# Three-layer compressed interaction network over pairwise products of 32 features

A Trainium2 kernel in raw Bass, and a series of changes to it. Each change is traced through the code, then its result is given.

The kernel handles 2048 samples as 128 chunks of 16 samples (512 columns), with buffers up to four deep and one looped section between unrolled ends. The sync queue copies the input twice into the DRAM tensor `x_rows` and loads each chunk from it as `x4`, the rotated windows `xrot`, and `xq`. The scalar engine puts `x4` into PSUM and applies ReLU and rounding; the vector engine forms the products; gpsimd and vector form the low halves `prodl`; the tensor engine contracts them in plain or three-pass split form. A prologue doubles, rotates and transposes the weights in buffers that the main loop later reuses (`prod0`, `prod1`, `direct`, `sums`). Hand-written semaphore counts order every crossing between engines.

## The reference

~~~python
import numpy as np
import jax
import jax.numpy as jnp
def _softmax(x, axis=-1):
    return jax.nn.softmax(x, axis=axis)
def _gelu(x):
    return jax.nn.gelu(x, approximate=True)
def _silu(x):
    return jax.nn.silu(x)
def _sigmoid(x):
    return jax.nn.sigmoid(x)
def _layernorm(x, axis=-1, eps=1e-05):
    m = jnp.mean(x, axis=axis, keepdims=True)
    v = jnp.var(x, axis=axis, keepdims=True)
    return (x - m) / jnp.sqrt(v + eps)
def _scatter_add(tgt, idx, src, axis=0):
    return tgt.at[idx].add(src)
def _segment_sum(src, seg, n):
    return jax.ops.segment_sum(src, seg, n)
kernel_name = 'mk_rec_standalone_d1_rec_r8_42b6b2'
def setup_inputs(seed: int=0):
    np.random.seed(seed)
    _w = jnp.asarray
    def _rec_inputs():
        import jax
        import jax.numpy as jnp
        _rk = jax.random.key(seed)
        r_x = -0.000520686 + 1.00062 * jax.random.normal(jax.random.fold_in(_rk, 1), (2048, 32, 32), jnp.float32)
        return r_x
    r_x = _rec_inputs()
    def _L0_rec_setup():
        import jax, jax.numpy as jnp
        import numpy as np
        def _cin(x, Ws, bs):
            B, F, D = x.shape
            h = x
            directs = []
            n_layers = len(Ws)
            for i, (W, b) in enumerate(zip(Ws, bs)):
                O = W.shape[0]
                H = h.shape[1]
                z = jnp.einsum('bhd,bmd,ohm->bod', h, x, W.reshape(O, H, F))
                z = jax.nn.relu(z + b[None, :, None])
                if i < n_layers - 1:
                    half = O // 2
                    h, direct = (z[:, :half, :], z[:, half:, :])
                else:
                    direct = z
                directs.append(direct)
            out = jnp.concatenate(directs, axis=1)
            return jnp.sum(out, axis=-1)
        key = jax.random.key(seed)
        ks = jax.random.split(key, 4)
        B, F, D = (256, 32, 32)
        x = jax.random.normal(ks[0], (B, F, D), dtype=jnp.float32)
        W0 = jax.random.normal(ks[1], (128, 32 * F), dtype=jnp.float32) * 0.05
        W1 = jax.random.normal(ks[2], (128, 64 * F), dtype=jnp.float32) * 0.05
        W2 = jax.random.normal(ks[3], (1, 64 * F), dtype=jnp.float32) * 0.05
        return {'x': x, 'W0': W0, 'b0': jnp.zeros((128,), jnp.float32), 'W1': W1, 'b1': jnp.zeros((128,), jnp.float32), 'W2': W2, 'b2': jnp.zeros((1,), jnp.float32)}
    _L0_rec_all = _L0_rec_setup()
    _L0_rec_in = {k: v for k, v in _L0_rec_all.items() if k in ('W0', 'b0', 'W1', 'b1', 'W2', 'b2')}
    del _L0_rec_all
    return {'r_x': r_x, 'L0_rec_W0': _L0_rec_in['W0'], 'L0_rec_b0': _L0_rec_in['b0'], 'L0_rec_W1': _L0_rec_in['W1'], 'L0_rec_b1': _L0_rec_in['b1'], 'L0_rec_W2': _L0_rec_in['W2'], 'L0_rec_b2': _L0_rec_in['b2']}
def reference(r_x, L0_rec_W0, L0_rec_b0, L0_rec_W1, L0_rec_b1, L0_rec_W2, L0_rec_b2):
    import jax
    import jax.numpy as jnp
    def _L0_rec_ref(x, W0, b0, W1, b1, W2, b2):
        import jax, jax.numpy as jnp
        import numpy as np
        def _cin(x, Ws, bs):
            B, F, D = x.shape
            h = x
            directs = []
            n_layers = len(Ws)
            for i, (W, b) in enumerate(zip(Ws, bs)):
                O = W.shape[0]
                H = h.shape[1]
                z = jnp.einsum('bhd,bmd,ohm->bod', h, x, W.reshape(O, H, F))
                z = jax.nn.relu(z + b[None, :, None])
                if i < n_layers - 1:
                    half = O // 2
                    h, direct = (z[:, :half, :], z[:, half:, :])
                else:
                    direct = z
                directs.append(direct)
            out = jnp.concatenate(directs, axis=1)
            return jnp.sum(out, axis=-1)
        return _cin(x, (W0, W1, W2), (b0, b1, b2))
    y = _L0_rec_ref(r_x, L0_rec_W0, L0_rec_b0, L0_rec_W1, L0_rec_b1, L0_rec_W2, L0_rec_b2)
    return y
_drawn_inputs = setup_inputs
def setup_inputs(seed=0):
    import zlib
    import numpy as np
    out = dict(_drawn_inputs(seed))
    spreads = {'L0_rec_b0': (0.0, 0.1), 'L0_rec_b1': (0.0, 0.1)}
    factors = {}
    for name, (base, spread) in spreads.items():
        noise = np.random.default_rng([zlib.crc32(name.encode()), seed]).standard_normal(out[name].shape)
        drawn = base * np.exp(spread * noise) if base else spread * noise
        out[name] = jnp.asarray(drawn.astype(out[name].dtype))
    for name, factor in factors.items():
        out[name] = (out[name] * factor).astype(out[name].dtype)
    return out
~~~

## The kernel

This version passes the check below.

~~~python
from contextlib import ExitStack
import concourse.bass as bass
from concourse import mybir
F32 = mybir.dt.float32
F32R = mybir.dt.float32r
ALU = mybir.AluOpType
RELU = mybir.ActivationFunctionType.Relu
COPY = mybir.ActivationFunctionType.Copy
AX_X = mybir.AxisListType.X
P = 128
Q = 32
BUFS = 4
def cin_kernel(nc, r_x, W0, b0, W1, b1, W2, b2, out):
    B, F, D = r_x.shape
    O = W0.shape[0]
    H = O // 2
    C = 512
    CB = C // D
    NC = B // CB
    NT = F // 4
    T0 = 4
    CQ = C // 4
    UNITS = [(0, 0, 4, "pool"), (1, 0, 4, "pool"), (0, 4, 4, "dve"), (1, 4, 2, "pool"), (1, 6, 2, None)]
    NU = len(UNITS)
    NS = sum(how is not None for *_, how in UNITS)
    FIRST = [sum(u[2] for u in UNITS[:n]) for n in range(NU + 1)]
    NTS = FIRST[NS]
    MADE = [0, 2, 1, 3, 4]
    TAKEN = [0, 4, 2, 1, 3]
    def tiles(n):
        return slice(FIRST[n], FIRST[n + 1])
    def parts(n):
        return [slice(t, t + 2) for t in range(FIRST[n], FIRST[n + 1], 2)]
    assert F == Q and D == Q and O == P and NC % BUFS == 0 and NC > 2 * BUFS
    with ExitStack() as ctx:
        def sb(name, shape, dtype=F32):
            return ctx.enter_context(nc.sbuf_tensor(name, shape, dtype))
        def ps(name, shape):
            return ctx.enter_context(nc.psum_tensor(name, shape, F32))
        def sem(name):
            return ctx.enter_context(nc.semaphore(name))
        x4 = sb("x4", [P, 2, C])
        xrot = sb("xrot", [P, BUFS, NT, C])
        xq = sb("xq", [P, BUFS, CQ])
        prod0 = sb("prod0", [P, T0, C])
        prod0h = sb("prod0h", [Q, C])
        prod1 = sb("prod1", [P, 2 * NT, C])
        prodh = sb("prodh", [P, NTS, C], F32R)
        prodl = sb("prodl", [P, NTS, C], F32R)
        h2 = sb("h2", [P, 2, C // 2])
        direct = sb("direct", [P, BUFS, C])
        w1rot = direct[:, :, :].rearrange("p b n -> p (b n)").rearrange(
            "p (a r i) -> p a r i", a=2, i=F)
        v = sb("v", [P, 2, CQ])
        zlast = sb("zlast", [P, B // 4])
        sums = sb("sums", [P, B])
        prod1flat = prod1[:, :, :].rearrange("p t n -> p (t n)")
        w0raw = prod1flat[:, 0:F * F]
        w1raw = prod0[:, :, :].rearrange("p t n -> p (t n)")
        wdbl = prod1flat[:, F * F:F * F + 3 * F * (2 * F + 1)].rearrange("p (n k) -> p n k", n=3)
        outT = prod1flat[:, 0:B // P * (O + 1)].rearrange("p (g k o) -> p g k o", k=4, o=O + 1)
        w0rot = sums[:, 0:(F // 2 + 1) * F].rearrange("p (r i) -> p r i", i=F)
        w0T = sb("w0T", [P, T0, O])
        w0hT = sb("w0hT", [Q, O])
        w1T = sb("w1T", [P, 2 * NT - NTS, O])
        w1Th = sb("w1Th", [P, NTS, O], F32R)
        w1Tl = sb("w1Tl", [P, NTS, O], F32R)
        w2s = sb("w2s", [P, 2 * F])
        b0s = sb("b0s", [P, 1])
        b1s = sb("b1s", [P, 1])
        b2s = sb("b2s", [P, 1])
        ident = sb("ident", [P, P])
        qsel = sb("qsel", [P, 4])
        z0 = ps("z0", [P, C])
        z1 = [ps(f"z1_{i}", [P, C]) for i in range(2)]
        h1 = [[ps("ha_0", [P, C]), ps("ha_1", [P, C])], [ps("hb", [P, C])] * 2]
        xps = ps("xps", [P, C])
        uz = ps("uz", [P, C])
        u = uz[:, 0:CQ]
        zT = uz[:, CQ:CQ + 4]
        s_w0 = sem("w0_in")
        s_w1 = sem("w1_in")
        s_w = sem("small_weights_in")
        s_w1d = sem("w1_doubled")
        s_first = sem("chunk0_written")
        s_cst0 = sem("const_cleared")
        s_cst = sem("const_ready")
        s_prep = sem("weights_step")
        s_wrot = sem("weights_rotated")
        s_tr = sem("weights_transposed")
        s_trc = sem("weights_copied")
        s_wl = sem("weights_low")
        s_slab = sem("slab_written")
        s_x = [sem(f"x_ready{i}") for i in range(BUFS)]
        s_xps = sem("x_in_psum")
        s_p0 = sem("prod0_ready")
        s_p0h = sem("prod0h_ready")
        s_z0 = sem("z0_done")
        s_h = sem("h_ready")
        s_z0r = sem("z0_read")
        s_p1 = [sem(f"prod1_ready{n}") for n in range(NU)]
        s_hi = [sem(f"high_ready{n}") for n in range(NS)]
        s_lo = [sem(f"low_ready{n}") for n in range(NS)]
        s_used = [sem(f"prod1_used{n}") for n in range(NU)]
        s_h2 = sem("h2_ready")
        s_z1r = sem("z1_read")
        s_u = sem("u_done")
        s_v = sem("v_ready")
        s_zT = sem("zT_done")
        s_zl = sem("zlast_ready")
        s_sum = sem("sums_ready")
        s_ot = sem("out_transposed")
        s_otc = sem("out_copied")
        s_out = sem("out_written")
        xrows = nc.dram_tensor("x_rows", [2 * F, B * D], F32).ap()
        slab_in = r_x.rearrange("(s b) f d -> s f b d", b=BUFS * CB)
        def slab_rows(i):
            return xrows[:, bass.ds(i * BUFS * C, BUFS * C)].rearrange("f (b d) -> f b d", d=D)
        def windows(cols):
            (row, _), run = cols.ap
            return bass.AP(cols.tensor, cols.offset, [[row, F], [4 * row, NT], run])
        outd = out.rearrange("(g p k) o -> p g k o", p=P, k=4)
        block = ctx.enter_context(nc.Block())
        def chunks(eng, first, step):
            for c in range(first, BUFS):
                step(c, c)
            with eng.Fori(1, NC // BUFS - 1) as i:
                for k in range(BUFS):
                    step(i * BUFS + k, k)
            for c in range(NC - BUFS, NC):
                step(c, c % BUFS)
        def known(c):
            return isinstance(c, int)
        def wait_from(eng, s, c, first, per, value):
            if not known(c) or c >= first:
                eng.wait_ge(s, value)
        def doubled(n):
            return wdbl[:, n, 0:2 * F * F].rearrange("o (h m) -> o h m", m=2 * F)
        def rotated(n, count):
            return wdbl[:, n, :].rearrange("o (h r) -> o r h", r=2 * F + 1)[:, 0:count, :]
        def low_half(eng, part):
            return eng.tensor_tensor(prodl[:, part, :], prod1[:, part, :], prodh[:, part, :].bitcast(F32),
                                     ALU.subtract)
        LOWS = [len(parts(n)) if UNITS[n][3] == "pool" else 1 for n in range(NS)]
        @block.sync
        def _(sp):
            def copy_slab(i):
                for half in range(2):
                    sp.dma_start(slab_rows(i)[F * half:F * half + F], slab_in[i]).then_inc(s_slab, 16)
            def copy_samples(a, b, done):
                for half in range(2):
                    sp.dma_start(slab_rows(0)[F * half:F * half + F, a:b], slab_in[0][:, a:b]).then_inc(done, 16)
            def load(c, k):
                if not known(c) or c >= BUFS:
                    sp.wait_ge(s_v, c - BUFS + 1)
                if known(c) and 2 <= c < BUFS:
                    sp.wait_ge(s_xps, c - 1)
                cols = xrows[0:F, bass.ds(c * C, C)]
                sp.dma_start(x4[:, k % 2, :], cols.unsqueeze(0).broadcast_to([4, F, C])).then_inc(s_x[k], 16)
                for q in range(4):
                    sp.dma_start(xrot[Q * q:Q * q + Q, k, :, :],
                                 windows(xrows[q:q + F, bass.ds(c * C, C)])).then_inc(s_x[k], 16)
                for j in range(2):
                    sp.dma_start(xq[2 * Q * j:2 * Q * j + 2 * Q, k, :],
                                 cols.rearrange("f (a j n) -> j a f n", a=2, j=2)[j]).then_inc(s_x[k], 16)
            def slab(i, last=False):
                sp.wait_ge(s_slab, 32 * i + 32)
                if not last:
                    copy_slab(i + 1)
                for k in range(BUFS):
                    load(i * BUFS + k, k)
            copy_samples(0, CB, s_first)
            copy_samples(CB, BUFS * CB, s_slab)
            sp.wait_ge(s_first, 32)
            load(0, 0)
            sp.wait_ge(s_slab, 32)
            for k in range(1, BUFS):
                load(k, k)
            copy_slab(1)
            with sp.Fori(1, NC // BUFS - 1) as i:
                slab(i)
            slab(NC // BUFS - 1, last=True)
            sp.wait_ge(s_otc, 2)
            sp.dma_start(outd, outT[:, :, :, :]).then_inc(s_out, 16)
            sp.wait_ge(s_out, 16)
        XDMAS = 7
        @block.gpsimd
        def _(pool):
            nc.gpsimd.memset(w2s[:], 0.0).then_inc(s_cst, 1)
            nc.gpsimd.memset(ident[:], 0.0).then_inc(s_cst0, 1)
            nc.gpsimd.memset(qsel[:], 0.0).then_inc(s_cst0, 1)
            pool.wait_ge(s_cst0, 2)
            nc.gpsimd.affine_select(out=ident[:], in_=ident[:], compare_op=ALU.not_equal, fill=1.0, base=0,
                                    pattern=[[-1, P]], channel_multiplier=1).then_inc(s_cst, 1)
            for q in range(4):
                pool.wait_ge(s_cst, q + 2)
                nc.gpsimd.memset(qsel[Q * q:Q * q + Q, q:q + 1], 1.0).then_inc(s_cst, 1)
            pool.wait_ge(s_cst, 6)
            pool.wait_ge(s_w1, 16)
            for n in range(2):
                w1v = w1raw[:, F * F * n:F * F * (n + 1)].rearrange("o (h m) -> o h m", m=F)
                for r in range(2):
                    nc.gpsimd.tensor_copy(doubled(1 + n)[:, :, F * r:F * r + F], w1v).then_inc(s_w1d, 1)
            def step(c, k):
                for n in MADE:
                    if UNITS[n][3] == "pool":
                        for j, part in enumerate(parts(n)):
                            pool.wait_ge(s_hi[n], LOWS[n] * c + j + 1)
                            low_half(nc.gpsimd, part).then_inc(s_lo[n], 1)
            chunks(pool, 0, step)
        ORDER = [(ab, t0 + j) for ab, t0, count, _ in UNITS for j in range(count)]
        GROUPS = 2 * NT // 4
        SPLIT_OF = [max(0, min(4, NTS - 4 * g)) for g in range(GROUPS)]
        def z1_tiles(g, a, b):
            return z1[g % 2][:, P * a:P * b].rearrange("p (t o) -> p t o", o=O)
        @block.tensor
        def _(pe):
            pe.wait_ge(s_cst, 6)
            pe.wait_ge(s_wrot, 1)
            for t in range(T0):
                mm = nc.tensor.transpose(z1[0][:, P * t:P * t + P],
                                         w0rot[:, 4 * t:4 * t + 4, :].rearrange("o r i -> o (r i)"), ident[:])
            mm.then_inc(s_tr, 1)
            nc.tensor.transpose(z1[1][0:Q, 0:P], w0rot[:, F // 2, :], ident[:]).then_inc(s_tr, 1)
            pe.wait_ge(s_wrot, 2)
            for g in range(GROUPS):
                pe.wait_ge(s_trc, g + 1)
                if g >= 2:
                    pe.wait_ge(s_wl, g - 1)
                for j in range(4):
                    ab, t = ORDER[4 * g + j]
                    mm = nc.tensor.transpose(z1[g % 2][:, P * j:P * j + P],
                                             w1rot[:, ab, 4 * t:4 * t + 4, :].rearrange("o r i -> o (r i)"), ident[:])
                mm.then_inc(s_tr, 1)
            pe.wait_ge(s_trc, 2 + GROUPS)
            pe.wait_ge(s_wl, GROUPS)
            def layer0(c, k):
                if not known(c) or c >= 1:
                    pe.wait_ge(s_z0r, c)
                pe.wait_ge(s_p0, c + 1)
                for t in range(T0):
                    nc.tensor.matmul(z0[:, :], w0T[:, t, :], prod0[:, t, :], start=(t == 0), stop=False)
                pe.wait_ge(s_p0h, c + 1)
                nc.tensor.matmul(z0[:, :], w0hT[:, :], prod0h[:, :], start=False, stop=True).then_inc(s_z0, 1)
            def unit(z, n, first, last):
                for t in range(FIRST[n], FIRST[n + 1]):
                    if n < NS:
                        passes = ((w1Th[:, t, :], prodh[:, t, :]), (w1Th[:, t, :], prodl[:, t, :]),
                                  (w1Tl[:, t, :], prodh[:, t, :]))
                    else:
                        passes = ((w1T[:, t - NTS, :], prod1[:, t, :]),)
                    for m, (w, p) in enumerate(passes):
                        mm = nc.tensor.matmul(z, w, p, start=first and t == FIRST[n] and m == 0,
                                              stop=last and t == FIRST[n + 1] - 1 and m == len(passes) - 1)
                mm.then_inc(s_used[n], 1)
            def layer1(c, k):
                if not known(c) or c >= 2:
                    pe.wait_ge(s_z1r, c - 1)
                for m, n in enumerate(TAKEN):
                    pe.wait_ge(*((s_lo[n], LOWS[n] * (c + 1)) if n < NS else (s_p1[n], c + 1)))
                    unit(z1[k % 2][:, :], n, m == 0, m == NU - 1)
                    if m == 0 and (not known(c) or c >= 1):
                        layer2_u(c - 1, (k - 1) % BUFS)
            def layer2_u(c, k):
                pe.wait_ge(s_h2, c + 1)
                if not known(c) or c >= 1:
                    pe.wait_ge(s_zl, c)
                for j in range(2):
                    mm = nc.tensor.matmul(u[H * j:H * j + H, :], w2s[:, :], h2[:, k % 2, CQ * j:CQ * j + CQ],
                                          start=True, stop=True)
                mm.then_inc(s_u, 1)
            def layer2_sum(c, k):
                pe.wait_ge(s_v, c + 1)
                nc.tensor.matmul(zT, v[:, k % 2, :], qsel[:, :], start=True, stop=True).then_inc(s_zT, 1)
            def step(c, k):
                if not known(c) or c + 1 < NC:
                    layer0(c + 1, (k + 1) % BUFS)
                layer1(c, k)
                if not known(c) or c >= 1:
                    layer2_sum(c - 1, (k - 1) % BUFS)
            layer0(0, 0)
            chunks(pe, 0, step)
            layer2_u(NC - 1, (NC - 1) % BUFS)
            layer2_sum(NC - 1, (NC - 1) % BUFS)
            pe.wait_ge(s_sum, NC)
            sv = sums[:, :].rearrange("o (g p k) -> o g k p", p=P, k=4)
            banks = [z1[0], z1[1], h1[0][0], h1[0][1]]
            for g in range(B // (4 * P)):
                for k in range(4):
                    mm = nc.tensor.transpose(banks[g][:, P * k:P * k + P], sv[:, g, k, :], ident[:])
            mm.then_inc(s_ot, 1)
            pe.wait_ge(s_zl, NC)
            for g in range(B // (4 * P)):
                mm = nc.tensor.matmul(uz[:, 4 * g:4 * g + 4], zlast[:, P * g:P * g + P], qsel[:, :], start=True,
                                      stop=True)
            mm.then_inc(s_ot, 1)
        @block.scalar
        def _(act):
            act.dma_start(w0raw, W0).then_inc(s_w0, 16)
            act.dma_start(w1raw, W1).then_inc(s_w1, 16)
            act.dma_start(b0s[:, :], b0.rearrange("(o a) -> o a", a=1)).then_inc(s_w, 16)
            act.wait_ge(s_cst, 1)
            for half in range(2):
                act.dma_start(w2s[H * half:H * half + H, F * half:F * half + F],
                              W2.rearrange("a (h m) -> (a h) m", m=F)).then_inc(s_w, 16)
            act.dma_start(b1s[:, :], b1.rearrange("(o a) -> o a", a=1)).then_inc(s_w, 16)
            act.dma_start(b2s[:, :], b2.rearrange("(o a) -> o a", a=1).broadcast_to([P, 1])).then_inc(s_w, 16)
            act.wait_ge(s_tr, 1)
            nc.scalar.copy(w0T[:, :, :].rearrange("p t o -> p (t o)"), z1[0][:, :]).then_inc(s_trc, 1)
            act.wait_ge(s_tr, 2)
            nc.scalar.copy(w0hT[:, :], z1[1][0:Q, 0:P]).then_inc(s_trc, 1)
            act.wait_ge(s_w1d, 4)
            for ab in range(2):
                for par in range(2):
                    last = nc.scalar.copy(w1rot[:, ab, par::2, :], rotated(1 + (par + ab) % 2, F)[:, par::2, :])
            last.then_inc(s_wrot, 1)
            for g in range(GROUPS):
                act.wait_ge(s_tr, g + 3)
                n = SPLIT_OF[g]
                if n:
                    cp = nc.scalar.copy(w1Th[:, 4 * g:4 * g + n, :], z1_tiles(g, 0, n))
                if n < 4:
                    cp = nc.scalar.copy(w1T[:, 4 * g + n - NTS:4 * g + 4 - NTS, :], z1_tiles(g, n, 4))
                cp.then_inc(s_trc, 1)
            def round_unit(c, n):
                act.wait_ge(s_p1[n], c + 1)
                if not known(c) or c >= 1:
                    act.wait_ge(s_used[n], c)
                for part in parts(n):
                    nc.scalar.copy(prodh[:, part, :], prod1[:, part, :]).then_inc(s_hi[n], 1)
            def after0(c, k):
                act.wait_ge(s_z0, c + 1)
                for ab in range(2):
                    back = 2 - ab
                    if not known(c) or c >= back:
                        act.wait_ge(s_p1[last_made[ab]], c - back + 1)
                    if ab == 0:
                        for half in range(2):
                            last = nc.scalar.activation(h1[0][k % 2][H * half:H * half + H, :], z0[0:H, :], RELU,
                                                        bias=b0s[0:H, :])
                    else:
                        for q in range(4):
                            s = Q * ((q + 1) % 2)
                            last = nc.scalar.activation(h1[1][k % 2][Q * q:Q * q + Q, :], z0[s:s + Q, :], RELU,
                                                        bias=b0s[s:s + Q, :])
                    last.then_inc(s_h, 1)
                if not known(c) or c >= BUFS:
                    act.wait_ge(s_sum, c - BUFS + 1)
                nc.scalar.activation(direct[0:H, k, :], z0[H:O, :], RELU, bias=b0s[H:O, :]).then_inc(s_z0r, 1)
            last_made = [[n for n in MADE if UNITS[n][0] == ab][-1] for ab in range(2)]
            def after1(c, k):
                act.wait_ge(s_used[TAKEN[-1]], c + 1)
                if not known(c) or c >= 2:
                    act.wait_ge(s_u, c - 1)
                z = z1[k % 2]
                for half in range(2):
                    last = nc.scalar.activation(h2[H * half:H * half + H, k % 2, :],
                                                z[0:H, C // 2 * half:C // 2 * (half + 1)], RELU, bias=b1s[0:H, :])
                last.then_inc(s_h2, 1)
                nc.scalar.activation(direct[H:O, k, :], z[H:O, :], RELU, bias=b1s[H:O, :]).then_inc(s_z1r, 1)
            def after2(c, k):
                act.wait_ge(s_zT, c + 1)
                nc.scalar.activation(zlast[:, bass.ds(4 * c, 4)].rearrange("p (a j) -> p j a", a=2),
                                     zT.rearrange("p (j a) -> p j a", a=2), RELU, bias=b2s[:, :]).then_inc(s_zl, 1)
            def copy_x(c, k):
                act.wait_ge(s_x[k], turns[0] * 16 * XDMAS if turns[0] is not None else (c // BUFS + 1) * 16 * XDMAS)
                if not known(c) or c >= 1:
                    act.wait_ge(s_p0, c)
                nc.scalar.copy(xps[:, :], x4[:, k % 2, :]).then_inc(s_xps, 1)
            turns = [None]
            def step(c, k):
                first, *others = [n for n in MADE if n < NS]
                round_unit(c, first)
                if not known(c) or c >= 1:
                    after1(c - 1, (k - 1) % BUFS)
                if not known(c) or c >= 2:
                    after2(c - 2, (k - 2) % BUFS)
                for n in others[:-1]:
                    round_unit(c, n)
                if not known(c) or c + 2 < NC:
                    if not known(c):
                        turns[0] = c0[0] + 1 if k + 2 < BUFS else c0[0] + 2
                    copy_x(c + 2, (k + 2) % BUFS)
                for n in others[-1:]:
                    round_unit(c, n)
                if not known(c) or c + 1 < NC:
                    after0(c + 1, (k + 1) % BUFS)
            c0 = [None]
            act.wait_ge(s_w, 16 * 5)
            copy_x(0, 0)
            copy_x(1, 1)
            after0(0, 0)
            for c in range(BUFS):
                step(c, c)
            with act.Fori(1, NC // BUFS - 1) as i:
                c0[0] = i
                for k in range(BUFS):
                    step(i * BUFS + k, k)
            turns[0] = None
            for c in range(NC - BUFS, NC):
                step(c, c % BUFS)
            after2(NC - 2, (NC - 2) % BUFS)
            after1(NC - 1, (NC - 1) % BUFS)
            after2(NC - 1, (NC - 1) % BUFS)
            act.wait_ge(s_ot, 2)
            nc.scalar.copy(outT[:, :, :, O:O + 1], uz[:, 0:B // P].rearrange("p (g k a) -> p g k a", k=4, a=1)
                           ).then_inc(s_otc, 1)
        @block.vector
        def _(dve):
            dve.wait_ge(s_w0, 16)
            w0v = w0raw.rearrange("o (h m) -> o h m", m=F)
            for r in range(2):
                nc.vector.tensor_tensor(doubled(0)[:, :, F * r:F * r + F], w0v, w0v.rearrange("o h m -> o m h"),
                                        ALU.add).then_inc(s_prep, 1)
            dve.wait_ge(s_prep, 2)
            nc.vector.tensor_copy(w0rot[:, :, :], rotated(0, F // 2 + 1)).then_inc(s_prep, 1)
            dve.wait_ge(s_prep, 3)
            nc.vector.tensor_scalar(w0rot[:, 0:F // 2 + 1:F // 2, :], w0rot[:, 0:F // 2 + 1:F // 2, :], 0.5, None,
                                    ALU.mult).then_inc(s_wrot, 1)
            for g in range(GROUPS):
                dve.wait_ge(s_trc, g + 3)
                n = SPLIT_OF[g]
                nc.vector.tensor_tensor(w1Tl[:, 4 * g:4 * g + n, :], z1_tiles(g, 0, n),
                                        w1Th[:, 4 * g:4 * g + n, :].bitcast(F32), ALU.subtract).then_inc(s_wl, 1)
            def layer0(c, k):
                dve.wait_ge(s_x[k], turns(c) * 16 * XDMAS)
                if not known(c) or c >= 1:
                    dve.wait_ge(s_z0, c)
                dve.wait_ge(s_xps, c + 1)
                nc.vector.tensor_tensor(prod0h[:, :], xps[0:Q, :], xrot[0:Q, k, T0, :], ALU.mult).then_inc(s_p0h, 1)
                nc.vector.tensor_tensor(prod0[:, :, :], xps[:, :].unsqueeze(1).broadcast_to([P, T0, C]),
                                        xrot[:, k, 0:T0, :], ALU.mult).then_inc(s_p0, 1)
            def layer1(c, k):
                for n in MADE:
                    ab, t0, count, how = UNITS[n]
                    dve.wait_ge(s_h, 2 * c + ab + 1)
                    if not known(c) or c >= 1:
                        dve.wait_ge(*((s_lo[n], LOWS[n] * c) if how else (s_used[n], c)))
                    nc.vector.tensor_tensor(prod1[:, tiles(n), :],
                                            h1[ab][k % 2][:, :].unsqueeze(1).broadcast_to([P, count, C]),
                                            xrot[:, k, t0:t0 + count, :], ALU.mult).then_inc(s_p1[n], 1)
                for n in range(NS):
                    if UNITS[n][3] == "dve":
                        dve.wait_ge(s_hi[n], len(parts(n)) * (c + 1))
                        low_half(nc.vector, tiles(n)).then_inc(s_lo[n], 1)
            def layer2(c, k):
                dve.wait_ge(s_u, c + 1)
                if not known(c) or c >= 2:
                    dve.wait_ge(s_zT, c - 1)
                nc.vector.tensor_tensor(v[:, k % 2, :], u, xq[:, k, :], ALU.mult).then_inc(s_v, 1)
                dve.wait_ge(s_z1r, c + 1)
                nc.vector.tensor_reduce(sums[:, bass.ds(c * CB, CB)],
                                        direct[:, k, :].rearrange("o (b d) -> o b d", d=D), AX_X,
                                        ALU.add).then_inc(s_sum, 1)
            index = [None]
            def turns(c):
                return c // BUFS + 1 if known(c) else index[0]
            def step(c, k):
                if not known(c) or c + 1 < NC:
                    layer0(c + 1, (k + 1) % BUFS)
                layer1(c, k)
                if not known(c) or c >= 1:
                    layer2(c - 1, (k - 1) % BUFS)
            layer0(0, 0)
            for c in range(BUFS):
                step(c, c)
            with dve.Fori(1, NC // BUFS - 1) as i:
                for k in range(BUFS):
                    index[0] = i + 1 if k < BUFS - 1 else i + 2
                    step(i * BUFS + k, k)
            for c in range(NC - BUFS, NC):
                step(c, c % BUFS)
            layer2(NC - 1, (NC - 1) % BUFS)
            dve.wait_ge(s_ot, 1)
            for g, bank in enumerate([z1[0], z1[1], h1[0][0], h1[0][1]]):
                last = nc.vector.tensor_copy(outT[:, g, :, 0:O], bank[:, :].rearrange("p (k o) -> p k o", k=4))
            last.then_inc(s_otc, 1)
_INS = ['r_x', 'L0_rec_W0', 'L0_rec_b0', 'L0_rec_W1', 'L0_rec_b1', 'L0_rec_W2', 'L0_rec_b2']
def kernel(**inputs):
    import numpy as _np
    import concourse.bacc as _bacc
    from concourse import mybir as _mybir
    from concourse.bass_utils import run_bass_kernel_spmd as _run
    nc = _bacc.Bacc("TRN2", target_bir_lowering=False, num_devices=1)
    arrays, args = {}, []
    for name in _INS:
        a = _np.ascontiguousarray(inputs[name])
        arrays[f"in_{name}_dram"] = a
        args.append(nc.dram_tensor(f"in_{name}_dram", a.shape, _mybir.dt.from_np(a.dtype), kind="ExternalInput").ap())
    shape = (inputs['r_x'].shape[0], inputs['L0_rec_W0'].shape[0] + 1)
    args.append(nc.dram_tensor("out_0_dram", shape, _mybir.dt.float32, kind="ExternalOutput").ap())
    cin_kernel(nc, *args)
    r = _run(nc, [arrays], core_ids=[0])
    return r.results[0]["out_0_dram"]
~~~

## The check

Each version is built for the chip and then run in the instruction-level simulator with its race detector on. The run must end, and the outputs must be finite and agree with the reference within bounds. A version can fail by a data race (a PSUM bank conflict among them), a semaphore race, a deadlock, NaN or inf, wrong values, a read of memory that it has not written, or a refusal by the build. The simulator fills memory that was never written with NaN and refuses most reads of bytes that still belong to an earlier tile.

## Change 1, to the kernel above

~~~diff
--- before.py
+++ after.py
@@ -134,6 +134,8 @@
         def wait_from(eng, s, c, first, per, value):
             if not known(c) or c >= first:
                 eng.wait_ge(s, value)
+        def w1v(n):
+            return w1raw[:, F * F * n:F * F * (n + 1)].rearrange("o (h m) -> o h m", m=F)
         def doubled(n):
             return wdbl[:, n, 0:2 * F * F].rearrange("o (h m) -> o h m", m=2 * F)
         def rotated(n, count):
@@ -170,9 +172,9 @@
                 for k in range(BUFS):
                     load(i * BUFS + k, k)
             copy_samples(0, CB, s_first)
-            copy_samples(CB, BUFS * CB, s_slab)
             sp.wait_ge(s_first, 32)
             load(0, 0)
+            copy_samples(CB, BUFS * CB, s_slab)
             sp.wait_ge(s_slab, 32)
             for k in range(1, BUFS):
                 load(k, k)
@@ -296,6 +298,12 @@
             mm.then_inc(s_ot, 1)
         @block.scalar
         def _(act):
+            def copy_x(c, k):
+                act.wait_ge(s_x[k], turns[0] * 16 * XDMAS if turns[0] is not None else (c // BUFS + 1) * 16 * XDMAS)
+                if not known(c) or c >= 1:
+                    act.wait_ge(s_p0, c)
+                nc.scalar.copy(xps[:, :], x4[:, k % 2, :]).then_inc(s_xps, 1)
+            turns = [None]
             act.dma_start(w0raw, W0).then_inc(s_w0, 16)
             act.dma_start(w1raw, W1).then_inc(s_w1, 16)
             act.dma_start(b0s[:, :], b0.rearrange("(o a) -> o a", a=1)).then_inc(s_w, 16)
@@ -305,15 +313,14 @@
                               W2.rearrange("a (h m) -> (a h) m", m=F)).then_inc(s_w, 16)
             act.dma_start(b1s[:, :], b1.rearrange("(o a) -> o a", a=1)).then_inc(s_w, 16)
             act.dma_start(b2s[:, :], b2.rearrange("(o a) -> o a", a=1).broadcast_to([P, 1])).then_inc(s_w, 16)
+            act.wait_ge(s_w1, 16)
+            for r in range(2):
+                nc.scalar.copy(doubled(2)[:, :, F * r:F * r + F], w1v(1)).then_inc(s_w1d, 1)
             act.wait_ge(s_tr, 1)
             nc.scalar.copy(w0T[:, :, :].rearrange("p t o -> p (t o)"), z1[0][:, :]).then_inc(s_trc, 1)
             act.wait_ge(s_tr, 2)
             nc.scalar.copy(w0hT[:, :], z1[1][0:Q, 0:P]).then_inc(s_trc, 1)
-            act.wait_ge(s_w1d, 4)
-            for ab in range(2):
-                for par in range(2):
-                    last = nc.scalar.copy(w1rot[:, ab, par::2, :], rotated(1 + (par + ab) % 2, F)[:, par::2, :])
-            last.then_inc(s_wrot, 1)
+            copy_x(0, 0)
             for g in range(GROUPS):
                 act.wait_ge(s_tr, g + 3)
                 n = SPLIT_OF[g]
@@ -387,7 +394,6 @@
                     after0(c + 1, (k + 1) % BUFS)
             c0 = [None]
             act.wait_ge(s_w, 16 * 5)
-            copy_x(0, 0)
             copy_x(1, 1)
             after0(0, 0)
             for c in range(BUFS):
~~~

The change adds a w1v helper, issues load(0, 0) before the second copy_samples, defines copy_x and calls copy_x(0, 0) earlier, and replaces the scalar block's w1rot copies with two copies into doubled(2). Two things are to be checked: whether w1rot is still written and s_wrot still reaches 2 for the tensor block, and whether doubled(2) and s_w1d are updated without conflict between gpsimd and scalar.

The scalar block's four copies into `w1rot`, closed by `last.then_inc(s_wrot, 1)`, are removed. The one increment of `s_wrot` left is on the vector block's `nc.vector.tensor_scalar(w0rot[...` line, so the count stops at 1. `pe.wait_ge(s_wrot, 2)` cannot pass and `w1rot` has no writer. That is a deadlock, but it shows only once the engines have run out of work.

The gpsimd block still runs `for n in range(2)` and at n = 1 writes both halves of `doubled(2)`, a view of `prod1`. The scalar block now writes the same two halves. Before its copies gpsimd waits for `s_cst` 6 and `s_w1` 16; scalar waits for `s_cst` 1 and `s_w1` 16. `s_w1d` collects 4 + 2 = 6 increments, and the wait on it went with the old copies.

Nothing orders the two writers of `prod1`: a data race, met early because both need only W1's DMA and gpsimd's constants. Both store `w1v(1)`, so a chip's bytes would agree; the `s_wrot` shortage would still hang it.

Verdict: it fails with a data race.

Result: the version failed with a data race.

~~~text
RaceCondition: Single-core race (core 0)
WRITE(prod1) without proper synchronization with prior op WRITE(prod1) which is Activation instruction #8, but this WRITE is only synchronized with Activation instructions through #0.
Prior Instruction I-1326 : ACT TensorCopy wait:S[w1_in]>=16 out=[dt.float32@prod1_set+5184:[[8192, 128], [64, 32], [1, 32]]] in=[dt.float32@prod0_set+1024:[[2048, 128], [1, 1024]]]  update:S[w1_doubled]++1
Current Instruction I-303 :  PL TensorCopy out=[dt.float32@prod1_set+5184:[[8192, 128], [64, 32], [1, 32]]] in=[dt.float32@prod0_set+1024:[[2048, 128], [1, 1024]]]  update:S[w1_doubled]++1
~~~

## Change 2, to the kernel above

~~~diff
--- before.py
+++ after.py
@@ -170,9 +170,9 @@
                 for k in range(BUFS):
                     load(i * BUFS + k, k)
             copy_samples(0, CB, s_first)
-            copy_samples(CB, BUFS * CB, s_slab)
             sp.wait_ge(s_first, 32)
             load(0, 0)
+            copy_samples(CB, BUFS * CB, s_slab)
             sp.wait_ge(s_slab, 32)
             for k in range(1, BUFS):
                 load(k, k)
@@ -296,6 +296,12 @@
             mm.then_inc(s_ot, 1)
         @block.scalar
         def _(act):
+            def copy_x(c, k):
+                act.wait_ge(s_x[k], turns[0] * 16 * XDMAS if turns[0] is not None else (c // BUFS + 1) * 16 * XDMAS)
+                if not known(c) or c >= 1:
+                    act.wait_ge(s_p0, c)
+                nc.scalar.copy(xps[:, :], x4[:, k % 2, :]).then_inc(s_xps, 1)
+            turns = [None]
             act.dma_start(w0raw, W0).then_inc(s_w0, 16)
             act.dma_start(w1raw, W1).then_inc(s_w1, 16)
             act.dma_start(b0s[:, :], b0.rearrange("(o a) -> o a", a=1)).then_inc(s_w, 16)
~~~

The change issues load(0, 0) ahead of the second copy_samples on the sync queue and adds a definition of copy_x and turns at the top of the scalar block. Two things are to be checked: whether load(0, 0) reads only x_rows columns covered by s_first, with later loads covered by s_slab, and whether every copy_x call sees the turns value meant for it given both definitions.

`copy_samples(0, CB, s_first)` issues two DMAs of 16 increments each. They write columns 0 to 511 of `x_rows`, rows 0 to 31 and 32 to 63. `sp.wait_ge(s_first, 32)` needs the full count of both. `load(0, 0)` reads columns 0 to 511, and its deepest window row is 3 + 31 + 28 = 62, so every byte it reads has landed. The second `copy_samples` writes columns 512 to 2047, disjoint from that load. Its two DMAs make up all 32 of the next wait on `s_slab`, since `copy_slab(1)` is issued later, and loads 1 to 3 read only behind that wait.

`copy_x` and `turns` are locals of the scalar function, bound at the top and bound again before `def step`. `copy_x(0, 0)`, `copy_x(1, 1)` and the calls in `step` all run after the second binding, and a closure looks `turns` up when called. `step` and the reset `turns[0] = None` therefore act on the list that `copy_x` reads. For chunk 0 it waits for 1 × 16 × 7 = 112, exactly the seven DMAs of `load(0, 0)`.

Verdict: it passes the check.

Result: the version passed the check.

## Change 3, on top of change 2

~~~diff
--- before.py
+++ after.py
@@ -134,6 +134,8 @@
         def wait_from(eng, s, c, first, per, value):
             if not known(c) or c >= first:
                 eng.wait_ge(s, value)
+        def w1v(n):
+            return w1raw[:, F * F * n:F * F * (n + 1)].rearrange("o (h m) -> o h m", m=F)
         def doubled(n):
             return wdbl[:, n, 0:2 * F * F].rearrange("o (h m) -> o h m", m=2 * F)
         def rotated(n, count):
@@ -195,12 +197,6 @@
             for q in range(4):
                 pool.wait_ge(s_cst, q + 2)
                 nc.gpsimd.memset(qsel[Q * q:Q * q + Q, q:q + 1], 1.0).then_inc(s_cst, 1)
-            pool.wait_ge(s_cst, 6)
-            pool.wait_ge(s_w1, 16)
-            for n in range(2):
-                w1v = w1raw[:, F * F * n:F * F * (n + 1)].rearrange("o (h m) -> o h m", m=F)
-                for r in range(2):
-                    nc.gpsimd.tensor_copy(doubled(1 + n)[:, :, F * r:F * r + F], w1v).then_inc(s_w1d, 1)
             def step(c, k):
                 for n in MADE:
                     if UNITS[n][3] == "pool":
@@ -311,15 +307,14 @@
                               W2.rearrange("a (h m) -> (a h) m", m=F)).then_inc(s_w, 16)
             act.dma_start(b1s[:, :], b1.rearrange("(o a) -> o a", a=1)).then_inc(s_w, 16)
             act.dma_start(b2s[:, :], b2.rearrange("(o a) -> o a", a=1).broadcast_to([P, 1])).then_inc(s_w, 16)
+            act.wait_ge(s_w1, 16)
+            for r in range(2):
+                nc.scalar.copy(doubled(2)[:, :, F * r:F * r + F], w1v(1)).then_inc(s_w1d, 1)
             act.wait_ge(s_tr, 1)
             nc.scalar.copy(w0T[:, :, :].rearrange("p t o -> p (t o)"), z1[0][:, :]).then_inc(s_trc, 1)
             act.wait_ge(s_tr, 2)
             nc.scalar.copy(w0hT[:, :], z1[1][0:Q, 0:P]).then_inc(s_trc, 1)
-            act.wait_ge(s_w1d, 4)
-            for ab in range(2):
-                for par in range(2):
-                    last = nc.scalar.copy(w1rot[:, ab, par::2, :], rotated(1 + (par + ab) % 2, F)[:, par::2, :])
-            last.then_inc(s_wrot, 1)
+            copy_x(0, 0)
             for g in range(GROUPS):
                 act.wait_ge(s_tr, g + 3)
                 n = SPLIT_OF[g]
@@ -393,7 +388,6 @@
                     after0(c + 1, (k + 1) % BUFS)
             c0 = [None]
             act.wait_ge(s_w, 16 * 5)
-            copy_x(0, 0)
             copy_x(1, 1)
             after0(0, 0)
             for c in range(BUFS):
@@ -423,11 +417,15 @@
             dve.wait_ge(s_prep, 3)
             nc.vector.tensor_scalar(w0rot[:, 0:F // 2 + 1:F // 2, :], w0rot[:, 0:F // 2 + 1:F // 2, :], 0.5, None,
                                     ALU.mult).then_inc(s_wrot, 1)
-            for g in range(GROUPS):
-                dve.wait_ge(s_trc, g + 3)
-                n = SPLIT_OF[g]
-                nc.vector.tensor_tensor(w1Tl[:, 4 * g:4 * g + n, :], z1_tiles(g, 0, n),
-                                        w1Th[:, 4 * g:4 * g + n, :].bitcast(F32), ALU.subtract).then_inc(s_wl, 1)
+            dve.wait_ge(s_w1, 16)
+            for r in range(2):
+                nc.vector.tensor_copy(doubled(1)[:, :, F * r:F * r + F], w1v(0)).then_inc(s_prep, 1)
+            dve.wait_ge(s_prep, 5)
+            dve.wait_ge(s_w1d, 2)
+            for ab in range(2):
+                for par in range(2):
+                    last = nc.vector.tensor_copy(w1rot[:, ab, par::2, :], rotated(1 + (par + ab) % 2, F)[:, par::2, :])
+            last.then_inc(s_wrot, 1)
             def layer0(c, k):
                 dve.wait_ge(s_x[k], turns(c) * 16 * XDMAS)
                 if not known(c) or c >= 1:
@@ -468,6 +466,11 @@
                 if not known(c) or c >= 1:
                     layer2(c - 1, (k - 1) % BUFS)
             layer0(0, 0)
+            for g in range(GROUPS):
+                dve.wait_ge(s_trc, g + 3)
+                n = SPLIT_OF[g]
+                nc.vector.tensor_tensor(w1Tl[:, 4 * g:4 * g + n, :], z1_tiles(g, 0, n),
+                                        w1Th[:, 4 * g:4 * g + n, :].bitcast(F32), ALU.subtract).then_inc(s_wl, 1)
             for c in range(BUFS):
                 step(c, c)
             with dve.Fori(1, NC // BUFS - 1) as i:
~~~

The change splits the w1 doubling between scalar and vector, builds w1rot on vector, calls copy_x(0, 0) earlier, and moves the w1Tl loop after layer0(0, 0). Two things are to be checked: whether all reads of w1raw finish before layer0(0, 0) overwrites prod0, and whether layer0(0, 0) gets s_x[0] and s_xps without needing any s_wl increment that now follows it.

`w1raw` is a view of `prod0`, and two engines read it. Scalar copies `w1v(1)` twice, raising `s_w1d` to 2. Vector copies `w1v(0)` twice, raising `s_prep` from 3 to 5. Vector then passes `dve.wait_ge(s_prep, 5)` and `dve.wait_ge(s_w1d, 2)` before it builds `w1rot`, and `layer0(0, 0)` stands later on the same strict FIFO queue. All four reads have completed before `prod0` is written, and `s_wrot` still reaches 2.

`layer0(0, 0)` waits for `s_x[0]` at 112 and `s_xps` at 1. The sync queue issues `load(0, 0)` after `s_first` alone. Scalar's `copy_x(0, 0)`, bound at the top in the version it starts from, stands ahead of the `GROUPS` loop. In front of it are `s_tr` 1 and 2, whose transposes need `s_cst` 6 and `s_wrot` 1 and no `s_wl`.

The first wait on `s_wl` is the tensor block's, at g = 2, for 1. By then vector can finish `layer0(0, 0)`, see `s_trc` 3 from group 0 and give `s_wl` 1. Groups 2 and 3 follow, and no circle closes.

Verdict: it passes the check.

Result: the version passed the check.

## Change 4, to the kernel above

~~~diff
--- before.py
+++ after.py
@@ -20,13 +20,14 @@
     NT = F // 4
     T0 = 4
     CQ = C // 4
-    UNITS = [(0, 0, 4, "pool"), (1, 0, 4, "pool"), (0, 4, 4, "dve"), (1, 4, 2, "pool"), (1, 6, 2, None)]
+    UNITS = [(0, 0, 4, "pool"), (1, 0, 4, "pool"), (0, 4, 4, "dve"), (1, 4, 2, "pool"), (1, 6, 2, "pool")]
     NU = len(UNITS)
     NS = sum(how is not None for *_, how in UNITS)
     FIRST = [sum(u[2] for u in UNITS[:n]) for n in range(NU + 1)]
+    INPLACE = NU - 1
     NTS = FIRST[NS]
     MADE = [0, 2, 1, 3, 4]
-    TAKEN = [0, 4, 2, 1, 3]
+    TAKEN = [0, 2, 1, 3, 4]
     def tiles(n):
         return slice(FIRST[n], FIRST[n + 1])
     def parts(n):
@@ -305,22 +306,19 @@
                               W2.rearrange("a (h m) -> (a h) m", m=F)).then_inc(s_w, 16)
             act.dma_start(b1s[:, :], b1.rearrange("(o a) -> o a", a=1)).then_inc(s_w, 16)
             act.dma_start(b2s[:, :], b2.rearrange("(o a) -> o a", a=1).broadcast_to([P, 1])).then_inc(s_w, 16)
+            act.wait_ge(s_w1, 16)
+            for r in range(2):
+                nc.scalar.copy(doubled(2)[:, :, F * r:F * r + F], w1v(1)).then_inc(s_w1d, 1)
             act.wait_ge(s_tr, 1)
             nc.scalar.copy(w0T[:, :, :].rearrange("p t o -> p (t o)"), z1[0][:, :]).then_inc(s_trc, 1)
             act.wait_ge(s_tr, 2)
             nc.scalar.copy(w0hT[:, :], z1[1][0:Q, 0:P]).then_inc(s_trc, 1)
-            act.wait_ge(s_w1d, 4)
-            for ab in range(2):
-                for par in range(2):
-                    last = nc.scalar.copy(w1rot[:, ab, par::2, :], rotated(1 + (par + ab) % 2, F)[:, par::2, :])
-            last.then_inc(s_wrot, 1)
+            copy_x(0, 0)
             for g in range(GROUPS):
                 act.wait_ge(s_tr, g + 3)
                 n = SPLIT_OF[g]
                 if n:
                     cp = nc.scalar.copy(w1Th[:, 4 * g:4 * g + n, :], z1_tiles(g, 0, n))
-                if n < 4:
-                    cp = nc.scalar.copy(w1T[:, 4 * g + n - NTS:4 * g + 4 - NTS, :], z1_tiles(g, n, 4))
                 cp.then_inc(s_trc, 1)
             def round_unit(c, n):
                 act.wait_ge(s_p1[n], c + 1)
~~~

The change makes the last unit a pool unit, reorders TAKEN, adds INPLACE, and in the scalar block replaces the w1rot and w1T copies with doubled(2) copies and an early copy_x(0, 0). Two things are to be checked: whether w1v and copy_x are bound where the scalar block calls them, and whether prodh, prodl, w1Th, w1Tl and w1T at the new NTS are allocatable in SBUF.

In the starting kernel `w1v` is a variable inside the gpsimd function, and `copy_x` is a local of the scalar function defined only after `after2`. The new scalar lines call `w1v(1)` and `copy_x(0, 0)` where neither is bound, a Python name error. Those lines stand in a body under `@block.scalar`, after `nc.Block()` is entered, while every `sb(...)` call comes earlier. Allocation is therefore tested first.

With five split units `NS` is 5 and `NTS` is 16. Per partition, `x4`, `xrot`, `xq`, `prod0`, `prod0h` and `prod1` take 4096 + 65536 + 2048 + 8192 + 2048 + 32768 = 114688 bytes. `prodh` and `prodl` now take 32768 each: 180224. `h2`, `direct`, `v`, `zlast`, `sums`, `w0T` and `w0hT` add 24064: 204288. `w1T` shrinks to zero tiles, and `w1Th` adds 8192: 212480.

The Trainium skill's SBUF page gives 224 KiB per partition less 16 KiB of DMA scratch, 212992 bytes. That leaves at most 512, and `w1Tl` needs 16 × 128 × 4 = 8192. The build stops at `w1Tl`.

Verdict: the build refuses it.

Result: the version was refused by the build.

~~~text
AssertionError: ran out of SBUF while allocating tensor w1Tl (dt.float32r[128, 16, 128]); need 8192B, have 352B (base=228992, top=229344)
  line 490, in kernel: cin_kernel(nc, *args)
  line 68, in cin_kernel: w1Tl = sb("w1Tl", [P, NTS, O], F32R)
  line 38, in sb: return ctx.enter_context(nc.sbuf_tensor(name, shape, dtype))
~~~

## Change 5, on top of change 3

~~~diff
--- before.py
+++ after.py
@@ -172,9 +172,9 @@
                 for k in range(BUFS):
                     load(i * BUFS + k, k)
             copy_samples(0, CB, s_first)
+            copy_samples(CB, BUFS * CB, s_slab)
             sp.wait_ge(s_first, 32)
             load(0, 0)
-            copy_samples(CB, BUFS * CB, s_slab)
             sp.wait_ge(s_slab, 32)
             for k in range(1, BUFS):
                 load(k, k)
@@ -292,12 +292,6 @@
             mm.then_inc(s_ot, 1)
         @block.scalar
         def _(act):
-            def copy_x(c, k):
-                act.wait_ge(s_x[k], turns[0] * 16 * XDMAS if turns[0] is not None else (c // BUFS + 1) * 16 * XDMAS)
-                if not known(c) or c >= 1:
-                    act.wait_ge(s_p0, c)
-                nc.scalar.copy(xps[:, :], x4[:, k % 2, :]).then_inc(s_xps, 1)
-            turns = [None]
             act.dma_start(w0raw, W0).then_inc(s_w0, 16)
             act.dma_start(w1raw, W1).then_inc(s_w1, 16)
             act.dma_start(b0s[:, :], b0.rearrange("(o a) -> o a", a=1)).then_inc(s_w, 16)
@@ -314,7 +308,6 @@
             nc.scalar.copy(w0T[:, :, :].rearrange("p t o -> p (t o)"), z1[0][:, :]).then_inc(s_trc, 1)
             act.wait_ge(s_tr, 2)
             nc.scalar.copy(w0hT[:, :], z1[1][0:Q, 0:P]).then_inc(s_trc, 1)
-            copy_x(0, 0)
             for g in range(GROUPS):
                 act.wait_ge(s_tr, g + 3)
                 n = SPLIT_OF[g]
@@ -388,6 +381,7 @@
                     after0(c + 1, (k + 1) % BUFS)
             c0 = [None]
             act.wait_ge(s_w, 16 * 5)
+            copy_x(0, 0)
             copy_x(1, 1)
             after0(0, 0)
             for c in range(BUFS):
@@ -426,6 +420,11 @@
                 for par in range(2):
                     last = nc.vector.tensor_copy(w1rot[:, ab, par::2, :], rotated(1 + (par + ab) % 2, F)[:, par::2, :])
             last.then_inc(s_wrot, 1)
+            for g in range(GROUPS):
+                dve.wait_ge(s_trc, g + 3)
+                n = SPLIT_OF[g]
+                nc.vector.tensor_tensor(w1Tl[:, 4 * g:4 * g + n, :], z1_tiles(g, 0, n),
+                                        w1Th[:, 4 * g:4 * g + n, :].bitcast(F32), ALU.subtract).then_inc(s_wl, 1)
             def layer0(c, k):
                 dve.wait_ge(s_x[k], turns(c) * 16 * XDMAS)
                 if not known(c) or c >= 1:
@@ -466,11 +465,6 @@
                 if not known(c) or c >= 1:
                     layer2(c - 1, (k - 1) % BUFS)
             layer0(0, 0)
-            for g in range(GROUPS):
-                dve.wait_ge(s_trc, g + 3)
-                n = SPLIT_OF[g]
-                nc.vector.tensor_tensor(w1Tl[:, 4 * g:4 * g + n, :], z1_tiles(g, 0, n),
-                                        w1Th[:, 4 * g:4 * g + n, :].bitcast(F32), ALU.subtract).then_inc(s_wl, 1)
             for c in range(BUFS):
                 step(c, c)
             with dve.Fori(1, NC // BUFS - 1) as i:
~~~

The change puts the second copy_samples back before load(0, 0), drops the early copy_x definition, calls copy_x(0, 0) after the scalar weight loop, and runs the w1Tl loop before layer0(0, 0). Two things are to be checked: whether the s_tr, s_trc and s_wl waits complete without anything from layer0(0, 0), and whether the remaining copy_x and turns are bound before copy_x(0, 0) runs.

Scalar raises `s_trc` to 1 and 2 from `s_tr` 1 and 2, and its group g turns `s_tr` g + 3 into `s_trc` g + 3. The tensor block's groups 0 and 1 need `s_wrot` 2 and `s_trc` 1 and 2, which gives `s_tr` 3 and 4, then `s_trc` 3 and 4. Vector answers with `s_wl` 1 and 2. Group 2 needs `s_trc` 3 and `s_wl` 1; group 3 needs `s_trc` 4 and `s_wl` 2. The chain ends at `s_trc` 6 and `s_wl` 4, the two counts awaited before the tensor block's `layer0`. No link waits for `s_x`, `s_xps` or `s_p0`, so the loop finishes ahead of vector's `layer0(0, 0)`.

The remaining `def copy_x` and `turns = [None]` stand before `def step`, and `copy_x(0, 0)` runs after `act.wait_ge(s_w, 16 * 5)`, so both names are bound. With `turns[0]` None it waits for 112, the seven DMAs of `load(0, 0)`, and raises `s_xps` to 1 for `layer0(0, 0)`. That gives `s_p0` 1, which `copy_x(1, 1)` needs. The second `copy_samples`, now issued earlier, writes columns from 512 up, which `load(0, 0)` does not read.

Verdict: it passes the check.

Result: the version passed the check.
